# A change to a kernel

A Trainium2 kernel in raw Bass. Each change is traced through the code before it is run; then its result is given, and at the end why.

## The inputs

From the reference program:

~~~python
kernel_name = 'mk_adaln_d2_jaxref_r8_474e20'
~~~

The reference program's inputs, by name, type and shape:

~~~text
L0_attn_hidden_states: float32 [8, 256, 256]
L0_attn_W_DKV_w: float32 [64, 256]
L0_attn_W_DKV_b: float32 [64]
L0_attn_W_UK_w: float32 [2048, 64]
L0_attn_W_UK_b: float32 [2048]
L0_attn_W_UV_w: float32 [2048, 64]
L0_attn_W_UV_b: float32 [2048]
L0_attn_W_KR_w: float32 [64, 128]
L0_attn_W_KR_b: float32 [64]
L0_attn_W_DQ_w: float32 [192, 256]
L0_attn_W_DQ_b: float32 [192]
L0_attn_W_UQ_w: float32 [2048, 192]
L0_attn_W_UQ_b: float32 [2048]
L0_attn_W_QR_w: float32 [64, 128]
L0_attn_W_QR_b: float32 [64]
L0_attn_W_O_w: float32 [256, 2048]
L0_attn_W_O_b: float32 [256]
L0_ffn_router_w: float32 [8, 256]
L0_ffn_gate_w: float32 [8, 688, 256]
L0_ffn_up_w: float32 [8, 688, 256]
L0_ffn_down_w: float32 [8, 256, 688]
L0_c: float32 [8, 256]
L0_wmod: float32 [256, 1536]
L1_attn_Wc: float32 [256, 64]
L1_attn_bc: float32 [64]
L1_attn_Wcq: float32 [64, 256]
L1_attn_bcq: float32 [256]
L1_attn_Wqr: float32 [64, 128]
L1_attn_bqr: float32 [128]
L1_attn_Wckv: float32 [256, 64]
L1_attn_bckv: float32 [64]
L1_attn_Wck: float32 [64, 256]
L1_attn_bck: float32 [256]
L1_attn_Wkr: float32 [256, 128]
L1_attn_bkr: float32 [128]
L1_attn_Wv: float32 [64, 256]
L1_attn_bv: float32 [256]
L1_attn_Wo: float32 [256, 256]
L1_attn_bo: float32 [256]
L1_ffn_gate_w: float32 [256, 8]
L1_ffn_w_gate_up: float32 [8, 256, 1024]
L1_ffn_w_down: float32 [8, 512, 256]
L1_ffn_shared_gate_up: float32 [256, 1024]
L1_ffn_shared_down: float32 [512, 256]
L1_c: float32 [8, 256]
L1_wmod: float32 [256, 1536]
~~~

## The kernel

This version passes the check below. Parts that the changes do not touch are left out, as marked.

~~~python
from contextlib import ExitStack
import numpy as np
import concourse.bass as bass
from concourse import mybir
F32 = mybir.dt.float32
U32 = mybir.dt.uint32
ALU = mybir.AluOpType
ACT = mybir.ActivationFunctionType
AX = mybir.AxisListType.X
P = 128
NBATCH, SEQ, HID = 8, 256, 256
TOK = NBATCH * SEQ
TILES = TOK // P
TPB = SEQ // P
HC = HID // P
NH = 16
QC, KVC, D0 = 192, 64, 128
# ... lines 18 to 24 stand in the diff
F0C = 6
F1C = 4
NSPARSE = (2 * TOK + NE * (P - 1)) // P
EPS = 1e-5
SA, CA, GA, SB, CB, GB = range(6)
CT_SA, CT_CA = 0, 2
class Sems:
    def __init__(self, nc, ctx):
        self.nc, self.all = nc, []
        ctx.callback(self.free)
    def free(self):
        self.nc.clear_and_free_semaphores(self.all)
        self.nc.all_engine_barrier()
    def __call__(self, name):
        self.all.append(self.nc.alloc_semaphore(name))
        return self.all[-1]
class Steps:
    def __init__(self, eng, sem):
        self.eng, self.sem, self.base, self.n = eng, sem, 0, 0
    def start(self, base):
        self.base, self.n = base, 0
    def done(self, ins):
        self.n += 1
        ins.then_inc(self.sem, 1)
        self.eng.wait_ge(self.sem, self.base + self.n)
ROW_STEPS = 6
def row_scales(dve, own, sb, var_ready, root_done):
    var, rstd, t = sb["var"][:], sb["rstd"][:], sb["root"][:]
    for k in range(TILES):
        ins = dve.bn_stats(sb["stats"][:, k, :], sb["x"][:, k, :])
    own.done(ins)
    for k in range(TILES):
        ins = dve.bn_aggr(sb["mv"][:, k, :], sb["stats"][:, k, :])
    own.done(ins)
    dve.tensor_scalar(var, sb["mv"][:, :, 1], EPS, None, ALU.add).then_inc(var_ready, 1)
    dve.wait_ge(root_done, 1)
    own.done(dve.reciprocal(rstd, t))
    own.done(dve.tensor_tensor(t, rstd, rstd, ALU.mult))
    own.done(dve.tensor_tensor(t, t, var, ALU.mult))
    own.done(dve.tensor_scalar(t, t, -0.5, 1.5, ALU.mult, ALU.add))
    dve.tensor_tensor(rstd, rstd, t, ALU.mult).then_inc(root_done, 1)
    dve.wait_ge(root_done, 2)
def row_roots(act, sb, var_ready, root_done):
    act.wait_ge(var_ready, 1)
    act.activation(sb["root"][:], sb["var"][:], ACT.Sqrt).then_inc(root_done, 1)
def row(buf, k):
    return buf[:, bass.ds(k, 1), :].rearrange("p o c -> p (o c)")
def normalise(dve, sb, tile, xn):
    return dve.tensor_scalar(xn, sb["x"][:, bass.ds(tile, 1), :].rearrange("p o c -> p (o c)"),
                             sb["mv"][:, bass.ds(tile, 1), 0], sb["rstd"][:, bass.ds(tile, 1)], ALU.subtract, ALU.mult)
def setup(nc, io, sb, modd, xs_dram):
    with ExitStack() as ctx:
        cT = ctx.enter_context(nc.sbuf_tensor("cT", [P, 2, HC, NBATCH], F32))
        wmod = ctx.enter_context(nc.sbuf_tensor("wmod", [P, 2, HC, 6 * HID], F32))
        mod = ctx.enter_context(nc.sbuf_tensor("mod", [NBATCH, 2, 6 * HID], F32))
        zero = ctx.enter_context(nc.sbuf_tensor("zero", [P, 4 * HID], F32))
        ps = ctx.enter_context(nc.psum_tensor("mod_ps", [P, 8, 512], F32))
        sem = Sems(nc, ctx)
        loaded, ident_loaded, zeroed, cleared = sem("su_loaded"), sem("su_ident"), sem("su_zeroed"), sem("su_cleared")
        silu_done, mod_ps_done, mod_rows, mod_cols_ps, mod_cols, stored, own_s = (
# ... lines 85 to 87 left out
        def _(sp):
            sp.dma_start(cT[:], io["cT"]).then_inc(loaded, 16)
            sp.dma_start(wmod[:], io["wmod"]).then_inc(loaded, 16)
            sp.dma_start(sb["ident"][:], io["ident"]).then_inc(ident_loaded, 16)
            sp.dma_start(sb["x"][:], io["x"].rearrange("(t p) c -> p t c", p=P)).then_inc(ident_loaded, 16)
# ... lines 93 to 107 left out
        def _(act):
            act.wait_ge(loaded, 32)
            act.activation(cT[:], cT[:], ACT.Silu).then_inc(silu_done, 1)
        @block.tensor
        def _(pe):
            pe.wait_ge(silu_done, 1)
            for l in range(2):
                for n in range(3):
                    for c in range(HC):
                        last = pe.matmul(ps[0:NBATCH, 3 * l + n, :], cT[:, l, c, :], wmod[:, l, c, n * 512:(n + 1) * 512],
                                         start=(c == 0), stop=(c == HC - 1))
            last.then_inc(mod_ps_done, 1)
            pe.wait_ge(ident_loaded, 32)
            pe.wait_ge(mod_rows, 1)
            for l in range(2):
                for j in range(4):
                    src = mod[:, l, j * P:(j + 1) * P]
                    last = pe.transpose(ps[:, 6, (l * 4 + j) * NBATCH:(l * 4 + j + 1) * NBATCH], src, sb["ident"][0:NBATCH, 0:NBATCH])
            last.then_inc(mod_cols_ps, 1)
        @block.vector
        def _(dve):
# ... lines 129 to 148 left out
            dve.tensor_copy(sb["modT"][:].rearrange("p l j b -> p (l j b)"), ps[:, 6, 0:2 * 4 * NBATCH]).then_inc(mod_cols, 1)
            dve.wait_ge(mod_cols, 1)
STEPS = 8
def attention0(nc, io, sb, modd):
    with ExitStack() as ctx:
# ... lines 154 to 156 left out
        wlat = s("wlat", [P, HC, QC + 2 * KVC])
        blat = s("blat", [P, 3])
# ... lines 159 to 161 left out
        bo = s("bo", [P, HID])
        ps = ctx.enter_context(nc.psum_tensor("l0_ps", [P, 8, 512], F32))
        ident = sb["ident"]
        var_ready, root_done, own_s, zeroed, ga_loaded, xn_ready, unit_ps, unit_sb = (
            q("var_ready"), q("root_done"), q("own"), q("zeroed"), q("ga_loaded"), q("xn_ready"), q("unit_ps"), q("unit_sb"))
        scores, max_ready, exp_done, prob_ready, pT_ps, pT_act, pT_dve, ctx_ps, ctx_sb, out_ps, out_read = (
            q("scores"), q("max_ready"), q("exp_done"), q("prob_ready"), q("pT_ps"), q("pT_act"), q("pT_dve"), q("ctx_ps"), q("ctx_sb"),
            q("out_ps"), q("out_read"))
        with ExitStack() as pre:
# ... lines 171 to 173 left out
            wuq, wuk, wuv, woT = t("wuq", [P, NH, QC]), t("wuk", [P, NH, KVC]), t("wuv", [P, NH, KVC]), t("woT", [P, NH, HID])
            bup, bo_row, ones = t("bup", [P, 2, NH]), t("bo_row", [1, 2, HID]), t("ones", [1, P])
            loaded, onesd, fold_ps, fold_sb, bias_row, bias_ps = r("pw_loaded"), r("pw_ones"), r("fold_ps"), r("fold_sb"), r("bias_row"), r("bias_ps")
            block = pre.enter_context(nc.Block())
            @block.sync
            def _(sp):
                for dst, name in ((wuq, "l0_wuq"), (wuk, "l0_wuk"), (wuv, "l0_wuv"), (woT, "l0_woT"), (bup, "l0_bup"),
                                  (wlat, "l0_wlat"), (blat, "l0_blat")):
                    sp.dma_start(dst[:], io[name]).then_inc(loaded, 16)
                sp.dma_start(bo_row[:, 0, :], io["l0_bo"]).then_inc(loaded, 16)
            @block.tensor
            def _(pe):
                pe.wait_ge(loaded, 16 * 8)
                for h in range(NH):
# ... lines 188 to 194 left out
                for h in range(NH):
                    r0, c0 = (h % 2) * KVC, (h // 2 % 2) * HID
                    pe.matmul(ps[r0:r0 + KVC, h // 4, c0:c0 + HID], wuv[:, h, :], woT[:, h, :], start=True, stop=True)
                for h in range(NH):
                    ins = pe.matmul(ps[0:1, 5, 0:HID], bup[:, 1, h:h + 1], woT[:, h, :], start=(h == 0), stop=(h == NH - 1))
                ins.then_inc(fold_ps, 1)
                pe.wait_ge(bias_row, 1)
                pe.matmul(ps[:, 6, 0:HID], ones[:], bo_row[:, 1, :], start=True, stop=True).then_inc(bias_ps, 1)
            @block.vector
            def _(dve):
                dve.memset(ones[:], 1.0).then_inc(onesd, 1)
                dve.wait_ge(fold_ps, 1)
                dve.tensor_copy(aq[:, 0, :].rearrange("p (b c) -> p b c", b=2), ps[:, 0:2, :])
                dve.tensor_copy(aqb[:], ps[:, 4, 0:NH // 2])
# ... lines 209 to 211 left out
                dve.wait_ge(onesd, 1)
                dve.wait_ge(loaded, 16 * 8)
                dve.tensor_tensor(bo_row[:, 1, :], ps[0:1, 5, 0:HID], bo_row[:, 0, :], ALU.add).then_inc(bias_row, 1)
                dve.wait_ge(bias_ps, 1)
                dve.tensor_copy(bo[:], ps[:, 6, 0:HID])
        hT = s("hT", [P, HC, SEQ])
        xn = s("xn", [P, TPB, HID])
# ... lines 219 to 221 left out
        qT = s("qT", [P, 2, NH // 2, SEQ])
# ... lines 223 to 225 left out
        ctxT = s("ctxT", [P, 2, NH // 2 * P])
        ga = s("ga", [P, NBATCH, HID])
        y = s("y", [P, HID])
        S = lambda st: ps[:, 2 * (st % 2):2 * (st % 2) + 2, :]
        C, O, U = ps[:, 6, 0:2 * P], ps[:, 6, 2 * P:2 * P + HID], ps[:, 7, :]
        block = ctx.enter_context(nc.Block())
        ACT_UNITS, DVE_UNITS = (0, 1, 5, 6, 7), (2, 3, 4)
        def batches(eng, batch):
            batch(0, 0, True, False)
            with eng.Fori(0, NBATCH // 2 - 1) as k:
                batch(2 * k + 1, 1, False, False)
                batch(2 * k + 2, 0, False, False)
            batch(NBATCH - 1, 1, False, True)
        @block.sync
        def _(sp):
            sp.dma_start(ga[:], modd[0:1, :, GA * HID:(GA + 1) * HID].to_broadcast([P, NBATCH, HID])).then_inc(ga_loaded, 16)
            sp.wait_ge(ga_loaded, 16)
# ... lines 243 to 249 stand in the diff
                    for t in range(TPB):
                        for c in range(HC):
                            ins = pe.transpose(U[:, c * SEQ + t * P:c * SEQ + (t + 1) * P], xn[:, t, c * P:(c + 1) * P], ident[:])
                elif u == 1:
                    for c in range(HC):
                        pe.matmul(U[:, 0:SEQ], wlat[:, c, 0:P], hT[:, c, :], start=(c == 0), stop=(c == HC - 1))
                    for c in range(HC):
                        ins = pe.matmul(U[0:QC - P, SEQ:2 * SEQ], wlat[:, c, P:QC], hT[:, c, :], start=(c == 0), stop=(c == HC - 1))
                elif u == 2:
                    for c in range(HC):
                        ins = pe.matmul(U[:, 0:SEQ], wlat[:, c, QC:QC + P], hT[:, c, :], start=(c == 0), stop=(c == HC - 1))
                elif u == 3:
                    for t in range(TPB):
                        ins = pe.transpose(U[:, t * KVC:(t + 1) * KVC], ckv[0:KVC, b, 0, t * P:(t + 1) * P], ident[0:KVC, 0:KVC])
# ... lines 264 to 270 left out
            def score(st, b):
# ... lines 272 to 274 left out
                ins.then_inc(scores, 1)
            def out(n, half):
                pe.wait_ge(ctx_sb, n + 1)
                for p in range(NH // 2):
                    ins = pe.matmul(O, ctxT[:, half, p * P:(p + 1) * P], wvo[:, p, :], start=(p == 0), stop=(p == NH // 2 - 1))
                ins.then_inc(out_ps, 1)
            def batch(i, b, first, last):
                for st in range(STEPS):
                    n = STEPS * i + st
                    pe.wait_ge(prob_ready, n + 1)
                    for j in range(4):
                        for k in range(TPB):
                            ins = pe.transpose(ps[:, 4 + j // 2, ((j % 2) * TPB + k) * P:((j % 2) * TPB + k + 1) * P],
                                               prob[:, st % 2, j, k * P:(k + 1) * P], ident[:])
                    ins.then_inc(pT_ps, 1)
                    if st % 4 == 0 and not (first and st == 0):
                        out(n - 1, 1 - st // 4)
                    if not (last and st + 2 >= STEPS):
# ... lines 293 to 298 stand in the diff
                        unit(i + 1, st, 1 - b)
                    pe.wait_ge(pT_act, n + 1)
                    pe.wait_ge(pT_dve, n + 1)
                    if not (first and st == 0):
                        pe.wait_ge(ctx_sb, n)
                    if st % 4 == 0 and not (first and st == 0):
                        pe.wait_ge(out_read, 2 * i + st // 4)
                    for j in range(4):
                        for k in range(TPB):
                            ins = pe.matmul(C[(j % 2) * KVC:(j % 2 + 1) * KVC, j // 2 * P:(j // 2 + 1) * P], ckvt[:, b, k, :],
                                            probT[:, j, k, :], start=(k == 0), stop=(k == TPB - 1))
# ... lines 310 to 315 stand in the diff
            score(1, 0)
            batches(pe, batch)
            out(STEPS * NBATCH - 1, 1)
        @block.scalar
        def _(act):
            def unit(i, u, b):
                act.wait_ge(unit_ps, STEPS * i + u + 1)
                if u == 0:
                    for c in range(HC):
                        ins = act.activation(hT[:, c, :], U[:, c * SEQ:(c + 1) * SEQ], ACT.Identity,
                                             scale=sb["modT"][:, 0, CT_CA + c, bass.ds(i, 1)], bias=sb["modT"][:, 0, CT_SA + c, bass.ds(i, 1)])
                elif u == 1:
                    act.activation(cq[:, 0, :], U[:, 0:SEQ], ACT.Identity, bias=blat[:, 0:1])
                    ins = act.activation(cq[0:QC - P, 1, :], U[0:QC - P, SEQ:2 * SEQ], ACT.Identity, bias=blat[0:QC - P, 1:2])
                else:
                    for n in range(2):
                        p = 2 * (u - 4) + n
                        ins = act.activation(qT[:, b, p, :], U[:, n * SEQ:(n + 1) * SEQ], ACT.Identity, bias=aqb[:, p:p + 1])
                ins.then_inc(unit_sb, 1)
            def exp(n, st):
                act.wait_ge(max_ready, n + 1)
                for j in range(4):
                    ins = act.activation(prob[:, st % 2, j, :], S(st)[:, j // 2, (j % 2) * SEQ:(j % 2 + 1) * SEQ], ACT.Exp,
                                         bias=mx[:, st % 2, j:j + 1], scale=SCALE0, accum_out=sums[:, st % 2, j:j + 1])
                ins.then_inc(exp_done, 1)
            def batch(i, b, first, last):
                for st in range(STEPS):
                    n = STEPS * i + st
                    act.wait_ge(pT_ps, n + 1)
                    act.activation(probT[:, 0:2, :, :].rearrange("p h k q -> p (h k q)"), ps[:, 4, :], ACT.Copy).then_inc(pT_act, 1)
                    if not (last and st + 2 >= STEPS):
                        exp(n + 2, st)
                    if not last and st in ACT_UNITS:
                        unit(i + 1, st, 1 - b)
            row_roots(act, sb, var_ready, root_done)
            for u in ACT_UNITS:
                unit(0, u, 0)
            exp(0, 0)
            exp(1, 1)
            batches(act, batch)
        @block.vector
        def _(dve):
            own = Steps(dve, own_s)
            def rows(i):
                for t in range(TPB):
                    ins = normalise(dve, sb, TPB * i + t, xn[:, t, :])
                ins.then_inc(xn_ready, 1)
            def unit(i, u, b):
                dve.wait_ge(unit_ps, STEPS * i + u + 1)
                if u == 2:
                    for h in range(2):
                        r = slice(h * KVC, (h + 1) * KVC)
                        ins = dve.tensor_scalar(ckv[r, b, h, :], U[r, 0:SEQ], blat[r, 2:3], None, ALU.add)
                elif u == 3:
                    ins = dve.tensor_copy(ckvt[:, b, :, :].rearrange("p t c -> p (t c)"), U[:, 0:TPB * KVC])
                else:
                    for n in range(2):
                        p = 2 * (u - 4) + n
                        ins = dve.tensor_scalar(qT[:, b, p, :], U[:, n * SEQ:(n + 1) * SEQ], aqb[:, p:p + 1], None, ALU.add)
                ins.then_inc(unit_sb, 1)
            def maxima(n, st):
                dve.wait_ge(scores, n + 1)
                own.done(dve.tensor_reduce(mx[:, st % 2, :], S(st).rearrange("p b (h k) -> p (b h) k", h=2), AX, ALU.max))
                dve.tensor_scalar(mx[:, st % 2, :], mx[:, st % 2, :], -SCALE0, None, ALU.mult).then_inc(max_ready, 1)
            def divide(n, st):
                dve.wait_ge(exp_done, n + 1)
                own.done(dve.reciprocal(rinv[:, st % 2, :], sums[:, st % 2, :]))
                for j in range(4):
                    ins = dve.tensor_scalar(prob[:, st % 2, j, :], prob[:, st % 2, j, :], rinv[:, st % 2, j:j + 1], None, ALU.mult)
# ... lines 385 to 388 left out
            def add_bias(tile):
                dve.wait_ge(out_ps, tile + 1)
                dve.tensor_tensor(y[:], O, bo[:], ALU.add).then_inc(out_read, 1)
            def residual(tile, i):
                x = row(sb["x"], tile)
                dve.wait_ge(out_read, tile + 1)
                own.done(dve.tensor_tensor(y[:], y[:], row(ga, i), ALU.mult))
                dve.tensor_tensor(x, x, y[:], ALU.add)
            def batch(i, b, first, last):
                if not first:
                    own.start(before + per_batch * (i - 1))
                for st in range(STEPS):
                    n = STEPS * i + st
                    if not (first and st == 0):
                        context(n - 1, st - 1)
                    if st == 0 and not last:
# ... lines 405 to 407 left out
                    if not (last and st == STEPS - 1):
                        divide(n + 1, st + 1)
                    finished = st % 4 == 0 and not (first and st == 0)
# ... lines 411 to 413 left out
                    if not (last and st + 2 >= STEPS):
# ... lines 415 to 417 left out
                    if not last and st in DVE_UNITS:
                        unit(i + 1, st, 1 - b)
                if not first:
                    assert last or own.n == per_batch, own.n
            dve.memset(ckv[:], 0.0).then_inc(zeroed, 1)
            row_scales(dve, own, sb, var_ready, root_done)
# ... lines 424 to 429 left out
            maxima(1, 1)
            divide(0, 0)
            per_batch = 2 * STEPS + 2
            before = own.n + per_batch - 1
            batches(dve, batch)
            context(STEPS * NBATCH - 1, STEPS - 1)
            add_bias(TILES - 1)
            residual(TILES - 1, NBATCH - 1)
def attention1(nc, io, sb, modd):
    with ExitStack() as ctx:
        s = lambda n, shape: ctx.enter_context(nc.sbuf_tensor(f"l1_{n}", shape, F32))
        sems = Sems(nc, ctx)
        q = lambda n: sems(f"l1_{n}")
        wlat = s("wlat", [P, HC, P])
# ... lines 444 to 538 stand in the diff
                                         scale=sb["modT"][:, 1, CT_CA + c, bass.ds(b, 1)], bias=sb["modT"][:, 1, CT_SA + c, bass.ds(b, 1)])
# ... lines 540 to 638 stand in the diff
    shared = TILES if l else 0
    nt = NSPARSE + shared
    FP = FC * P
    half = F // 2
    with ExitStack() as ctx:
        s = lambda n, shape, dt=F32: ctx.enter_context(nc.sbuf_tensor(f"m{l}_{n}", shape, dt))
        sems = Sems(nc, ctx)
        q = lambda n: sems(f"m{l}_{n}")
        wg, wu = s("wg", [P, HC, ne, F]), s("wu", [P, HC, ne, F])
        wd = s("wd", [P, ne * FC, HID])
        pos = s("pos", [P, 2, TILES], U32)
        prob = s("prob", [P, 2, TILES])
        eid = s("eid", [1, nt], U32)
        w_loaded = q("w_loaded")
        with ExitStack() as rc:
            t_ = lambda n, shape, dt=F32: rc.enter_context(nc.sbuf_tensor(f"r{l}_{n}", shape, dt))
# ... lines 655 to 660 left out
            var_ready, root_done = r("var_ready"), r("root_done")
            hT = t_("hT", [P, 2, HC, P])
# ... lines 663 to 671 left out
            ps = rc.enter_context(nc.psum_tensor(f"r{l}_ps", [P, 8, 512], F32))
            mods, shared_sent = [r("mods0"), r("mods1")], r("shared_sent")
            own_s, loaded, mods_free, h_ready, hT_ps, hT_sb, logits, masks, ranks, diff, e2, pos_ready, sent = (
                r("own"), r("loaded"), r("mods_free"), r("h_ready"), r("hT_ps"), r("hT_sb"), r("logits"), r("masks"),
# ... lines 676 to 678 left out
            def _(sp):
                sp.dma_start(wr[:], io[f"l{l}_wr"]).then_inc(loaded, 16)
                sp.dma_start(cst[:, 0:2 * P + 96], io["cst"]).then_inc(loaded, 16)
                sp.dma_start(wd[:], io[f"l{l}_wd"]).then_inc(w_loaded, 16)
                sp.dma_start(wg[:], io[f"l{l}_wg"]).then_inc(w_loaded, 16)
                sp.dma_start(wu[:], io[f"l{l}_wu"]).then_inc(w_loaded, 16)
# ... lines 685 to 691 left out
            def _(act):
                row_roots(act, sb, var_ready, root_done)
                with act.Fori(0, NBATCH) as i:
                    for t in range(TPB):
                        act.wait_ge(hT_ps, TPB * i + t + 1)
                        act.activation(hT[:, t, :, :].rearrange("p c q -> p (c q)"), ps[:, t, 0:HID], ACT.Copy).then_inc(hT_sb, 1)
                act.wait_ge(diff, 1)
                act.activation(sm[:, 3, :], sm[:, 2, :], ACT.Exp).then_inc(e2, 1)
            @block.tensor
            def _(pe):
                pe.wait_ge(loaded, 32)
                with pe.Fori(0, NBATCH) as i:
                    for t in range(TPB):
                        pe.wait_ge(h_ready, TPB * i + t + 1)
                        pe.wait_ge(hT_sb, TPB * i + t + 1)
                        for c in range(HC):
                            ins = pe.transpose(ps[:, t, c * P:(c + 1) * P], hcur[:, t, c * P:(c + 1) * P], sb["ident"][:])
                        ins.then_inc(hT_ps, 1)
                        pe.wait_ge(hT_sb, TPB * i + t + 3)
                        for c in range(HC):
                            ins = pe.matmul(ps[:, 2, bass.ds((TPB * i + t) * NE, NE)], hT[:, t, c, :], wr[:, c, :], start=(c == 0), stop=(c == HC - 1))
# ... lines 713 to 718 left out
            def _(dve):
                own = Steps(dve, own_s)
                dve.memset(rk[:, 0, :, :], 0.0).then_inc(mods_free, 2)
                dve.memset(rk[:, 1, :, :], 0.0).then_inc(hT_sb, 2)
                dve.wait_ge(loaded, 32)
                row_scales(dve, own, sb, var_ready, root_done)
                per = TPB * 2 * 2
                with dve.Fori(0, NBATCH // 2) as i:
                    own.start(per * i + ROW_STEPS)
                    for u in range(2):
                        dve.wait_ge(mods[u], 16 * i + 16)
                        for t in range(TPB):
# ... lines 731 to 734 left out
                            dve.wait_ge(hT_sb, tile + 1)
# ... lines 736 to 754 left out
                dve.tensor_tensor(v(4), v(2), v(3), ALU.add).then_inc(masks, 1)
                dve.tensor_tensor(sm[:, 2, :], sm[:, 1, :], sm[:, 0, :], ALU.subtract).then_inc(diff, 1)
# ... lines 757 to 794 left out
            def _(pool):
                with pool.Fori(0, NBATCH // 2) as i:
                    for u in range(2):
                        pool.wait_ge(mods_free, 2 * i + u + 1)
                        pool.dma_start(modb[:, u, :, :].rearrange("p k c -> p (k c)"),
                                       modd[l, bass.ds(2 * i + u, 1), SB * HID:(CB + 1) * HID].to_broadcast([P, 2 * HID])).then_inc(mods[u], 16)
# ... lines 801 to 806 left out
        with ExitStack() as ec:
            t_ = lambda n, shape, dt=F32: ec.enter_context(nc.sbuf_tensor(f"e{l}_{n}", shape, dt))
# ... lines 809 to 816 left out
            ps = ec.enter_context(nc.psum_tensor(f"e{l}_ps", [P, 8, 512], F32))
            pad_zero, x_loaded, xT_ps, xT_sb, g_ps, u_ps, silu_done, a_ready, aT_ps, aT_act, aT_dve, y_ps, y_sb, y_st = (
# ... lines 819 to 824 left out
            def _(sp):
# ... lines 826 to 830 left out
                with sp.Fori(0, (nt - 1) // 2) as i:
                    for u in (0, 1):
                        sp.wait_ge(xT_ps, 2 * i + u + 1)
                        load(2 * i + u + 2, u)
                        sp.wait_ge(y_sb, 2 * i + u + 2)
                        sp.dma_start(ys[bass.ds((2 * i + u) * P, P), :], yo[:, u, :]).then_inc(y_st[u], 16)
# ... lines 837 to 842 left out
            def _(pe):
                def rows(j, u, loads):
# ... lines 845 to 848 left out
                    ins.then_inc(xT_ps, 1)
# ... lines 850 to 859 left out
                def turn(j, u):
                    pe.wait_ge(a_ready, 2 * j + 4)
                    for k in range(FC):
                        ins = pe.transpose(ps[:, 4 + k // 4, (k % 4) * P:(k % 4 + 1) * P], a[:, u, k * P:(k + 1) * P], sb["ident"][:])
                    ins.then_inc(aT_ps, 1)
# ... lines 865 to 891 left out
            def _(act):
                def xt(j, u):
                    act.wait_ge(xT_ps, j + 1)
                    act.activation(xT[:, u, :, :].rearrange("p c q -> p (c q)"), ps[:, 6, 0:HID], ACT.Copy).then_inc(xT_sb, 1)
# ... lines 896 to 900 left out
                def at(j):
                    act.wait_ge(aT_ps, j + 1)
                    act.activation(aT[:, 0:NA, :].rearrange("p k q -> p (k q)"), ps[:, 4, 0:NA * P], ACT.Copy).then_inc(aT_act, 1)
# ... lines 904 to 915 left out
            def _(dve):
# ... lines 917 to 921 left out
                def mul(j, u):
                    for n in range(2):
                        dve.wait_ge(silu_done, 2 * j + n + 1)
                        dve.wait_ge(u_ps, 2 * j + n + 1)
                        dve.tensor_tensor(a[:, u, n * half:(n + 1) * half], sg[:, n * half:(n + 1) * half], ps[:, 2 + n, 0:half],
                                          ALU.mult).then_inc(a_ready, 1)
# ... lines 928 to 952 left out
        with ExitStack() as fc:
            t_ = lambda n, shape, dt=F32: fc.enter_context(nc.sbuf_tensor(f"c{l}_{n}", shape, dt))
# ... lines 955 to 961 left out
            gb_loaded, x_new, own_s, out_st = r("gb_loaded"), r("x_new"), r("own"), r("out_st")
            block = fc.enter_context(nc.Block())
            @block.sync
            def _(sp):
                sp.dma_start(gb[:], modd[l:l + 1, :, GB * HID:(GB + 1) * HID].to_broadcast([P, NBATCH, HID])).then_inc(gb_loaded, 16)
# ... lines 967 to 985 left out
            def _(dve):
                own = Steps(dve, own_s)
                dve.wait_ge(gb_loaded, 16)
                for t in range(TILES):
# ... lines 990 to 999 left out
                    dve.tensor_tensor(sb["x"][:, t, :], sb["x"][:, t, :], acc, ALU.add).then_inc(x_new, 1)
def program(nc, io, out):
    with ExitStack() as ctx:
        sb = {
            "x": ctx.enter_context(nc.sbuf_tensor("x_tok", [P, TILES, HID], F32)),
            "ident": ctx.enter_context(nc.sbuf_tensor("ident_sb", [P, P], F32)),
            "stats": ctx.enter_context(nc.sbuf_tensor("row_stats", [P, TILES, 6], F32)),
            "mv": ctx.enter_context(nc.sbuf_tensor("row_mv", [P, TILES, 2], F32)),
            "var": ctx.enter_context(nc.sbuf_tensor("row_var", [P, TILES], F32)),
            "root": ctx.enter_context(nc.sbuf_tensor("row_root", [P, TILES], F32)),
            "rstd": ctx.enter_context(nc.sbuf_tensor("row_rstd", [P, TILES], F32)),
            "modT": ctx.enter_context(nc.sbuf_tensor("modT", [P, 2, 4, NBATCH], F32)),
# ... lines 1012 to 1020 left out
def layout(i):
# ... lines 1022 to 1036 left out
    heads = lambda w: np.ascontiguousarray(w.reshape(NH, D0, -1).transpose(1, 0, 2))
# ... lines 1038 to 1057 left out
    wqkv = np.zeros((P, 896), f)
# ... lines 1059 to 1076 left out
def kernel(**inputs):
# ... lines 1078 to 1081 left out
    io = {k: nc.dram_tensor(f"in_{k}", v.shape, F32, kind="ExternalInput").ap() for k, v in arrays.items()}
# ... lines 1083 to 1086 left out
~~~

## The check

Each version is built for the chip and then run in the instruction-level simulator with its race detector on. The run must end, and the outputs must be finite and agree with the reference within bounds. A version can fail by a data race, a semaphore race, a deadlock, NaN or inf, wrong values, a read of memory that it has not written, or a refusal by the build. The simulator fills memory that was never written with NaN and refuses most reads of bytes that still belong to an earlier tile.

## Change 1, to the kernel above

~~~diff
--- before.py
+++ after.py
@@ -18,7 +18,7 @@
 SCALE0 = 1.0 / float(np.sqrt(D0))
 DH, DRH = 16, 8
 DQK = DH + DRH
-CH, POOL_S, POOL_V = 4, 1, 1
+POOL_S, POOL_V = 12, 11
 SCALE1 = 1.0 / float(np.sqrt(DH + DRH))
 NE = 8
 F0, F1 = 688, 512
@@ -243,7 +243,7 @@
         @block.tensor
         def _(pe):
             def unit(i, u, b):
-                if not (isinstance(i, int) and STEPS * i + u == 0):
+                if u != 3 and not (isinstance(i, int) and STEPS * i + u == 0):
                     pe.wait_ge(unit_sb, STEPS * i + u)
                 if u == 0:
                     pe.wait_ge(xn_ready, i + 1)
@@ -293,6 +293,8 @@
                         ahead = (st + 2) % STEPS
                         if ahead < 4:
                             pe.wait_ge(unit_sb, STEPS * (i + (st + 2) // STEPS) + 4 + ahead + 1)
+                        if st == 3 and not last:
+                            pe.wait_ge(unit_sb, STEPS * (i + 1) + 3)
                         pe.wait_ge(exp_done, n + 1)
                         score(ahead, (b + (st + 2) // STEPS) % 2)
                     if not last:
@@ -310,6 +312,8 @@
                     ins.then_inc(ctx_ps, 1)
             pe.wait_ge(zeroed, 1)
             for u in range(STEPS):
+                if u == 3:
+                    pe.wait_ge(unit_sb, 3)
                 unit(0, u, 0)
             pe.wait_ge(unit_sb, STEPS)
             score(0, 0)
@@ -444,95 +448,109 @@
         blat = s("blat", [P, 1])
         wqkv = s("wqkv", [P, 384 + 512])
         wkr = s("wkr", [P, HC, P])
-        btok = s("btok", [P, 1024])
+        btok = s("btok", [1, 1024])
+        bo = s("bo", [1, HID])
+        ones = s("ones", [1, P])
         wo = s("wo", [P, HC, HID])
         rope = s("rope", [P, 2, TPB, DRH])
-        bo = s("bo", [P, HID])
         ga = s("ga", [P, NBATCH, HID])
         shift = s("shift", [P, TILES])
         xn = s("xn", [P, HID])
         hT = s("hT", [P, HC, P])
         cT = s("cT", [P, P])
-        qk = s("qk", [P, 2, NH, DQK])
+        raw = s("raw", [P, 2, 2 * NH, DRH])
+        qk = s("qk", [P, 2, 2, NH, DQK])
         rt = s("rt", [P, 2, 2 * NH, DRH])
-        v = s("v", [P, DH, NH])
-        prod = s("prod", [P, CH, NH // CH, NH * DQK])
-        sc = s("sc", [P, NH, NH])
+        v = s("v", [P, TILES, DH, NH])
+        sprod = s("sprod", [P, 2, NH, NH * DQK])
+        vprod = s("vprod", [P, NH, DH * NH])
+        sc = s("sc", [P, 2, NH, NH])
         red = s("red", [P, 3, NH])
-        o = s("o", [P, NH, DH])
+        o = s("o", [P, NH * DH])
         oT = s("oT", [P, HC, P])
         y = s("y", [P, HID])
         ps = ctx.enter_context(nc.psum_tensor("l1_ps", [P, 8, 512], F32))
-        var_ready, root_done, shift_ready, loaded, own_s, pool_own = (
-            q("var_ready"), q("root_done"), q("shift_ready"), q("loaded"), q("own"), q("pool_own"))
-        xn_ready, xT_ps, hT_sb, lat_ps, lat_sb, tok_ps, tok_read, qk_ready = (
-            q("xn_ready"), q("xT_ps"), q("hT_sb"), q("lat_ps"), q("lat_sb"), q("tok_ps"), q("tok_read"), q("qk_ready"))
-        s_prod, s_red, sc_ready, exp_done, p_ready, v_prod, o_ready, oT_ps, oT_sb, out_ps, out_read = (
-            q("s_prod"), q("s_red"), q("sc_ready"), q("exp_done"), q("p_ready"), q("v_prod"), q("o_ready"), q("oT_ps"), q("oT_sb"),
-            q("out_ps"), q("out_read"))
+        var_ready, root_done, shift_ready, loaded, own_s, onesd = (
+            q("var_ready"), q("root_done"), q("shift_ready"), q("loaded"), q("own"), q("ones"))
+        xn_ready, xT_ps, hT_sb, lat_ps, lat_sb, tok_ps, tok_sb, qk_ready = (
+            q("xn_ready"), q("xT_ps"), q("hT_sb"), q("lat_ps"), q("lat_sb"), q("tok_ps"), q("tok_sb"), q("qk_ready"))
+        pool_sprod, dve_sprod, sc_ready, exp_done, p_ready, pool_vprod, o_ready, oT_ps, oT_sb, out_ps, out_read = (
+            q("pool_sprod"), q("dve_sprod"), q("sc_ready"), q("exp_done"), q("p_ready"), q("pool_vprod"), q("o_ready"), q("oT_ps"),
+            q("oT_sb"), q("out_ps"), q("out_read"))
         block = ctx.enter_context(nc.Block())
         LOADS = 9
         ident = sb["ident"]
-        HG = NH // CH
-        def pipeline(eng, first, both, last):
-            first(0)
-            with eng.Fori(0, TILES // 2 - 1) as i:
-                both(2 * i, 0, i)
-                both(2 * i + 1, 1, i)
-            both(TILES - 2, 0, NBATCH - 1)
-            last(TILES - 1)
-        def score_product(eng, c):
-            return eng.tensor_tensor(prod[:, c, :, :].rearrange("p i (j d) -> p i j d", j=NH),
-                                     qk[:, 0, c * HG:(c + 1) * HG, :].rearrange("p i (o d) -> p i o d", o=1).to_broadcast([P, HG, NH, DQK]),
-                                     qk[:, 1, :, :].rearrange("p (o j) d -> p o j d", o=1).to_broadcast([P, HG, NH, DQK]), ALU.mult)
-        def value_product(eng, c):
-            return eng.tensor_tensor(prod[:, c, :, 0:DH * NH].rearrange("p i (d j) -> p i d j", d=DH),
-                                     sc[:, c * HG:(c + 1) * HG, :].rearrange("p i (o j) -> p i o j", o=1).to_broadcast([P, HG, DH, NH]),
-                                     v[:].rearrange("p (o d) j -> p o d j", o=1).to_broadcast([P, HG, DH, NH]), ALU.mult)
+        def tiles(eng, turn):
+            for t in (0, 1):
+                turn(t, t, 0, t == 0, TILES)
+            with eng.Fori(1, TILES // 2 - 2) as i:
+                turn(2 * i, 0, i, False, TILES)
+                turn(2 * i + 1, 1, i, False, TILES)
+            for t in range(TILES - 4, TILES):
+                turn(t, t % 2, t // 2, False, TILES - 1 - t)
+        def score_product(eng, u, a, b):
+            n = b - a
+            return eng.tensor_tensor(sprod[:, u, a:b, :].rearrange("p i (j d) -> p i j d", j=NH),
+                                     qk[:, u, 0, a:b, :].rearrange("p i (o d) -> p i o d", o=1).to_broadcast([P, n, NH, DQK]),
+                                     qk[:, u, 1, :, :].rearrange("p (o j) d -> p o j d", o=1).to_broadcast([P, n, NH, DQK]), ALU.mult)
+        def value_product(eng, t, u, a, b):
+            n = b - a
+            return eng.tensor_tensor(vprod[:, a:b, :].rearrange("p i (d j) -> p i d j", d=DH),
+                                     sc[:, u, a:b, :].rearrange("p i (o j) -> p i o j", o=1).to_broadcast([P, n, DH, NH]),
+                                     v[:, bass.ds(t, 1), :, :].to_broadcast([P, n, DH, NH]), ALU.mult)
         @block.sync
         def _(sp):
-            for dst, name in ((wlat, "l1_wlat"), (blat, "l1_blat"), (wqkv, "l1_wqkv"), (wkr, "l1_wkr"), (wo, "l1_wo"), (rope, "l1_rope")):
+            for dst, name in ((wlat, "l1_wlat"), (blat, "l1_blat"), (wqkv, "l1_wqkv"), (wkr, "l1_wkr"), (wo, "l1_wo"), (rope, "l1_rope"),
+                              (btok, "l1_btok"), (bo, "l1_bo")):
                 sp.dma_start(dst[:], io[name]).then_inc(loaded, 16)
-            sp.dma_start(btok[:], io["l1_btok"].to_broadcast([P, 1024])).then_inc(loaded, 16)
-            sp.dma_start(bo[:], io["l1_bo"].to_broadcast([P, HID])).then_inc(loaded, 16)
             sp.dma_start(ga[:], modd[1:2, :, GA * HID:(GA + 1) * HID].to_broadcast([P, NBATCH, HID])).then_inc(loaded, 16)
         @block.tensor
         def _(pe):
             def front(t, u):
+                bank = 2 + 2 * u
                 pe.wait_ge(xn_ready, t + 1)
                 for c in range(HC):
                     ins = pe.transpose(ps[:, 0, c * P:(c + 1) * P], xn[:, c * P:(c + 1) * P], ident[:])
                 ins.then_inc(xT_ps, 1)
+                if not isinstance(t, int) or t > 1:
+                    pe.wait_ge(tok_sb, t - 1)
+                for n in range(2):
+                    pe.matmul(ps[:, bank + n, :], ones[:], btok[:, n * 512:(n + 1) * 512], start=True, stop=False)
                 pe.wait_ge(hT_sb, t + 1)
                 for c in range(HC):
                     ins = pe.matmul(ps[:, 1, 0:P], wlat[:, c, :], hT[:, c, :], start=(c == 0), stop=(c == HC - 1))
                 ins.then_inc(lat_ps, 1)
-                pe.wait_ge(tok_read, t + 1)
                 for c in range(HC):
-                    pe.matmul(ps[:, 2 + 2 * u, 384:512], hT[:, c, :], wkr[:, c, :], start=(c == 0), stop=(c == HC - 1))
+                    pe.matmul(ps[:, bank, 384:512], hT[:, c, :], wkr[:, c, :], start=False, stop=False)
                 pe.wait_ge(lat_sb, t + 1)
-                pe.matmul(ps[:, 2 + 2 * u, 0:384], cT[:], wqkv[:, 0:384], start=True, stop=True)
-                pe.matmul(ps[:, 3 + 2 * u, :], cT[:], wqkv[:, 384:896], start=True, stop=True).then_inc(tok_ps, 1)
-            def tail(t):
+                pe.matmul(ps[:, bank, 0:384], cT[:], wqkv[:, 0:384], start=False, stop=True)
+                pe.matmul(ps[:, bank + 1, :], cT[:], wqkv[:, 384:896], start=False, stop=True).then_inc(tok_ps, 1)
+            def tail(t, first):
                 pe.wait_ge(o_ready, t + 1)
                 for c in range(HC):
-                    ins = pe.transpose(ps[:, 6, c * P:(c + 1) * P], o[:, c * (NH // HC):(c + 1) * (NH // HC), :].rearrange("p i d -> p (i d)"), ident[:])
+                    ins = pe.transpose(ps[:, 6, c * P:(c + 1) * P], o[:, c * P:(c + 1) * P], ident[:])
                 ins.then_inc(oT_ps, 1)
+                if not first:
+                    pe.wait_ge(out_read, t)
+                pe.matmul(ps[:, 7, 0:HID], ones[:], bo[:], start=True, stop=False)
                 pe.wait_ge(oT_sb, t + 1)
-                pe.wait_ge(out_read, t + 1)
                 for c in range(HC):
-                    ins = pe.matmul(ps[:, 7, 0:HID], oT[:, c, :], wo[:, c, :], start=(c == 0), stop=(c == HC - 1))
+                    ins = pe.matmul(ps[:, 7, 0:HID], oT[:, c, :], wo[:, c, :], start=False, stop=(c == HC - 1))
                 ins.then_inc(out_ps, 1)
-            def both(t, u, b):
-                front(t + 1, 1 - u)
-                tail(t)
+            def turn(t, u, i, first, left):
+                if left >= 3:
+                    front(t + 3, 1 - u)
+                tail(t, first)
             pe.wait_ge(loaded, 16 * LOADS)
-            pipeline(pe, lambda t: front(t, 0), both, tail)
+            pe.wait_ge(onesd, 1)
+            for t in range(3):
+                front(t, t % 2)
+            tiles(pe, turn)
         @block.scalar
         def _(act):
-            def front(t, b):
-                act.activation(xn[:], sb["x"][:, bass.ds(t, 1), :].rearrange("p o c -> p (o c)"), ACT.Identity,
-                               scale=sb["rstd"][:, bass.ds(t, 1)], bias=shift[:, bass.ds(t, 1)]).then_inc(xn_ready, 1)
+            def front(t, u, b):
+                act.activation(xn[:], row(sb["x"], t), ACT.Identity, scale=sb["rstd"][:, bass.ds(t, 1)],
+                               bias=shift[:, bass.ds(t, 1)]).then_inc(xn_ready, 1)
                 act.wait_ge(xT_ps, t + 1)
                 for c in range(HC):
                     ins = act.activation(hT[:, c, :], ps[:, 0, c * P:(c + 1) * P], ACT.Identity,
@@ -540,99 +558,113 @@
                 ins.then_inc(hT_sb, 1)
                 act.wait_ge(lat_ps, t + 1)
                 act.activation(cT[:], ps[:, 1, 0:P], ACT.Identity, bias=blat[:]).then_inc(lat_sb, 1)
-            def middle(t):
+                act.wait_ge(tok_ps, t + 1)
+                if not isinstance(t, int) or t > 1:
+                    act.wait_ge(pool_sprod, t - 1)
+                    act.wait_ge(dve_sprod, t - 1)
+                bank = 2 + 2 * u
+                heads = lambda a: a.rearrange("p (h d) -> p h d", h=NH)
+                act.activation(qk[:, u, 0, :, 0:DH], heads(ps[:, bank, 0:256]), ACT.Copy)
+                act.activation(raw[:, u, :, :].rearrange("p h d -> p (h d)"), ps[:, bank, 256:512], ACT.Copy)
+                act.activation(qk[:, u, 1, :, 0:DH], heads(ps[:, bank + 1, 0:256]), ACT.Copy)
+                act.activation(v[:, bass.ds(t, 1), :, :].rearrange("p o d j -> p j (o d)"), heads(ps[:, bank + 1, 256:512]),
+                               ACT.Copy).then_inc(tok_sb, 1)
+            def exp(t, u):
                 act.wait_ge(sc_ready, t + 1)
-                act.activation(sc[:], sc[:], ACT.Exp, scale=SCALE1).then_inc(exp_done, 1)
-            def tail(t):
-                act.wait_ge(oT_ps, t + 2)
+                act.activation(sc[:, u, :, :], sc[:, u, :, :], ACT.Exp, scale=SCALE1).then_inc(exp_done, 1)
+            def turn(t, u, i, first, left):
+                if left >= 3:
+                    front(t + 3, 1 - u, i + (u + 3) // 2)
+                if left >= 1:
+                    exp(t + 1, 1 - u)
+                act.wait_ge(oT_ps, t + 1)
                 act.activation(oT[:].rearrange("p c q -> p (c q)"), ps[:, 6, 0:HID], ACT.Copy).then_inc(oT_sb, 1)
-            def both(t, u, b):
-                middle(t)
-                front(t + 1, b + u)
-                tail(t)
-            def last(t):
-                middle(t)
-                tail(t)
             act.wait_ge(loaded, 16 * LOADS)
             row_roots(act, sb, var_ready, root_done)
             act.wait_ge(shift_ready, 1)
-            pipeline(act, lambda t: front(t, 0), both, last)
+            for t in range(3):
+                front(t, t % 2, t // 2)
+            exp(0, 0)
+            tiles(act, turn)
         @block.gpsimd
         def _(pool):
-            with pool.Fori(0, TILES) as t:
+            def scores(t, u):
                 pool.wait_ge(qk_ready, t + 1)
-                for c in range(POOL_S):
-                    score_product(pool, c).then_inc(s_prod, 1)
+                if not isinstance(t, int) or t > 1:
+                    pool.wait_ge(sc_ready, t - 1)
+                score_product(pool, u, NH - POOL_S, NH).then_inc(pool_sprod, 1)
+            def turn(t, u, i, first, left):
                 pool.wait_ge(p_ready, t + 1)
-                for c in range(POOL_V):
-                    value_product(pool, c).then_inc(v_prod, 1)
+                value_product(pool, t, u, NH - POOL_V, NH).then_inc(pool_vprod, 1)
+                if left >= 2:
+                    scores(t + 2, u)
+            scores(0, 0)
+            scores(1, 1)
+            tiles(pool, turn)
         @block.vector
         def _(dve):
             own = Steps(dve, own_s)
-            per_tile = 6 + (CH > POOL_S) + (CH > POOL_V) + 1
+            def rotate(t, u):
+                dve.wait_ge(tok_sb, t + 1)
+                r = raw[:, u, :, :]
+                table = lambda n, a, b: rope[:, n, u:u + 1, a:b].to_broadcast([P, 2 * NH, b - a])
+                hf = DRH // 2
+                dve.tensor_tensor(rt[:, 0, :, :], r, table(0, 0, DRH), ALU.mult)
+                dve.tensor_tensor(rt[:, 1, :, 0:hf], r[:, :, hf:DRH], table(1, 0, hf), ALU.mult)
+                own.done(dve.tensor_tensor(rt[:, 1, :, hf:DRH], r[:, :, 0:hf], table(1, hf, DRH), ALU.mult))
+                dve.tensor_tensor(qk[:, u, :, :, DH:DQK].rearrange("p n h d -> p (n h) d"), rt[:, 0, :, :], rt[:, 1, :, :],
+                                  ALU.add).then_inc(qk_ready, 1)
+                dve.wait_ge(qk_ready, t + 1)
+                score_product(dve, u, 0, NH - POOL_S).then_inc(dve_sprod, 1)
+            def scores(t, u):
+                dve.wait_ge(dve_sprod, t + 1)
+                dve.wait_ge(pool_sprod, t + 1)
+                own.done(dve.tensor_reduce(sc[:, u, :, :], sprod[:, u, :, :].rearrange("p i (j d) -> p i j d", j=NH), AX, ALU.add))
+                own.done(dve.tensor_reduce(red[:, 0, :], sc[:, u, :, :], AX, ALU.max))
+                dve.tensor_tensor(sc[:, u, :, :], sc[:, u, :, :], each(0), ALU.subtract).then_inc(sc_ready, 1)
+            each = lambda k: red[:, k, :].rearrange("p (i o) -> p i o", o=1).to_broadcast([P, NH, NH])
+            def probabilities(t, u):
+                dve.wait_ge(exp_done, t + 1)
+                own.done(dve.tensor_reduce(red[:, 1, :], sc[:, u, :, :], AX, ALU.add))
+                own.done(dve.reciprocal(red[:, 2, :], red[:, 1, :]))
+                dve.tensor_tensor(sc[:, u, :, :], sc[:, u, :, :], each(2), ALU.mult).then_inc(p_ready, 1)
+            def values(t, u, first):
+                dve.wait_ge(p_ready, t + 1)
+                own.done(value_product(dve, t, u, 0, NH - POOL_V))
+                dve.wait_ge(pool_vprod, t + 1)
+                if not first:
+                    dve.wait_ge(oT_ps, t)
+                dve.tensor_reduce(o[:], vprod[:].rearrange("p i (d j) -> p (i d) j", d=DH), AX, ALU.add).then_inc(o_ready, 1)
             def output(t, b):
-                x = sb["x"][:, bass.ds(t, 1), :].rearrange("p o c -> p (o c)")
+                x = row(sb["x"], t)
                 dve.wait_ge(out_ps, t + 1)
-                dve.tensor_tensor(y[:], ps[:, 7, 0:HID], bo[:], ALU.add).then_inc(out_read, 1)
-                dve.wait_ge(out_read, t + 2)
-                own.done(dve.tensor_tensor(y[:], y[:], ga[:, bass.ds(b, 1), :].rearrange("p o c -> p (o c)"), ALU.mult))
+                dve.tensor_tensor(y[:], ps[:, 7, 0:HID], row(ga, b), ALU.mult).then_inc(out_read, 1)
+                dve.wait_ge(out_read, t + 1)
                 dve.tensor_tensor(x, x, y[:], ALU.add)
-            def heavy(t, u, pending):
-                own.start(ROW_STEPS if pending is None else per_tile * t + ROW_STEPS - 1)
-                bank = 2 + 2 * u
-                dve.wait_ge(tok_ps, t + 1)
-                heads = lambda a, w: a.rearrange("p (h d) -> p h d", d=w)
-                dve.tensor_tensor(qk[:, 0, :, 0:DH], heads(ps[:, bank, 0:256], DH), heads(btok[:, 0:256], DH), ALU.add)
-                dve.tensor_tensor(qk[:, :, :, DH:DQK], ps[:, bank, 256:512].rearrange("p (n h d) -> p n h d", n=2, d=DRH),
-                                  btok[:, 256:512].rearrange("p (n h d) -> p n h d", n=2, d=DRH), ALU.add)
-                dve.tensor_tensor(qk[:, 1, :, 0:DH], heads(ps[:, bank + 1, 0:256], DH), heads(btok[:, 512:768], DH), ALU.add)
-                own.done(dve.tensor_tensor(v[:].rearrange("p d j -> p j d"), heads(ps[:, bank + 1, 256:512], DH), heads(btok[:, 768:1024], DH), ALU.add))
-                r = qk[:].rearrange("p n h d -> p (n h) d")[:, :, DH:DQK]
-                cs = lambda n, a, b: rope[:, n, u:u + 1, a:b].to_broadcast([P, 2 * NH, b - a])
-                hf = DRH // 2
-                dve.tensor_tensor(rt[:, 0, :, :], r, cs(0, 0, DRH), ALU.mult)
-                dve.tensor_tensor(rt[:, 1, :, 0:hf], r[:, :, hf:DRH], cs(1, 0, hf), ALU.mult).then_inc(tok_read, 1)
-                own.done(dve.tensor_tensor(rt[:, 1, :, hf:DRH], r[:, :, 0:hf], cs(1, hf, DRH), ALU.mult))
-                own_ins = dve.tensor_tensor(r, rt[:, 0, :, :], rt[:, 1, :, :], ALU.add)
-                own_ins.then_inc(qk_ready, 1)
-                dve.wait_ge(qk_ready, t + 1)
-                for c in range(POOL_S, CH):
-                    ins = score_product(dve, c)
-                if POOL_S < CH:
-                    own.done(ins)
-                if pending is not None:
-                    output(*pending)
-                for c in [*range(POOL_S, CH), *range(POOL_S)]:
-                    if c < POOL_S:
-                        dve.wait_ge(s_prod, POOL_S * t + c + 1)
-                    ins = dve.tensor_reduce(sc[:, c * HG:(c + 1) * HG, :], prod[:, c, :, :].rearrange("p i (j d) -> p i j d", j=NH), AX, ALU.add)
-                own.done(ins)
-                row = lambda k: red[:, k, :].rearrange("p (i o) -> p i o", o=1).to_broadcast([P, NH, NH])
-                own.done(dve.tensor_reduce(red[:, 0, :], sc[:], AX, ALU.max))
-                dve.tensor_tensor(sc[:], sc[:], row(0), ALU.subtract).then_inc(sc_ready, 1)
-                dve.wait_ge(exp_done, t + 1)
-                own.done(dve.tensor_reduce(red[:, 1, :], sc[:], AX, ALU.add))
-                own.done(dve.reciprocal(red[:, 2, :], red[:, 1, :]))
-                dve.tensor_tensor(sc[:], sc[:], row(2), ALU.mult).then_inc(p_ready, 1)
-                dve.wait_ge(p_ready, t + 1)
-                for c in range(POOL_V, CH):
-                    ins = value_product(dve, c)
-                if POOL_V < CH:
-                    own.done(ins)
-                dve.wait_ge(oT_ps, t + 1)
-                for c in [*range(POOL_V, CH), *range(POOL_V)]:
-                    if c < POOL_V:
-                        dve.wait_ge(v_prod, POOL_V * t + c + 1)
-                    ins = dve.tensor_reduce(o[:, c * HG:(c + 1) * HG, :], prod[:, c, :, 0:DH * NH].rearrange("p i (d j) -> p i d j", d=DH), AX, ALU.add)
-                ins.then_inc(o_ready, 1)
-                assert own.n == per_tile - (pending is None), own.n
-            dve.memset(prod[:, 0, 0, 0:1], 0.0).then_inc(tok_read, 2)
-            dve.memset(prod[:, 0, 0, 1:2], 0.0).then_inc(out_read, 1)
-            dve.memset(prod[:, 0, 0, 2:3], 0.0).then_inc(oT_ps, 1)
+            def turn(t, u, i, first, left):
+                if left > 0:
+                    own.start(before + 6 * t)
+                if left >= 2:
+                    rotate(t + 2, u)
+                if not first:
+                    output(t - 1, i - (1 - u))
+                if left >= 1:
+                    scores(t + 1, 1 - u)
+                values(t, u, first)
+                if left >= 1:
+                    probabilities(t + 1, 1 - u)
+                assert left < 2 or own.n == 6, own.n
+            dve.memset(ones[:], 1.0).then_inc(onesd, 1)
             dve.wait_ge(loaded, 16 * LOADS)
             row_scales(dve, own, sb, var_ready, root_done)
             dve.scalar_tensor_tensor(shift[:], sb["mv"][:, :, 0], -1.0, sb["rstd"][:], ALU.mult, ALU.mult).then_inc(shift_ready, 1)
-            pipeline(dve, lambda t: heavy(t, 0, None), lambda t, u, b: heavy(t + 1, 1 - u, (t, b)), lambda t: output(t, NBATCH - 1))
+            rotate(0, 0)
+            rotate(1, 1)
+            scores(0, 0)
+            probabilities(0, 0)
+            before = own.n
+            tiles(dve, turn)
+            output(TILES - 1, NBATCH - 1)
 def mixture(nc, io, sb, modd, l, xs, ys, out):
     F, FC = ((F0, F0C), (F1, F1C))[l]
     ne = NE + l
~~~

### Trace

1. Hunks in order.
- Constants: `CH` goes; `POOL_S, POOL_V = 12, 11` become head counts.
- PE `unit` in attention0 skips its `unit_sb` wait for u 3; a wait for `STEPS * (i + 1) + 3` is added at st 3 of `batch`, and one for 3 in the prologue.
- attention1 buffers: `btok`, `bo` become one row, `ones` and `raw` are new, `qk`, `sprod`, `sc` get two slots, `v` 16 slots, `vprod` is separate.
- attention1 semaphores: `tok_read`, `s_prod`, `s_red`, `v_prod`, `pool_own` go; `onesd`, `tok_sb`, `pool_sprod`, `dve_sprod`, `pool_vprod` come.
- Loop: `tiles` replaces `pipeline`.
- PE: bias goes in through K=1 matmuls in banks 2 to 5 and 7; fronts run three tiles ahead.
- ACT empties banks 2 to 5; Pool and DVE split heads; DVE is cut into rotate, scores, probabilities, values, output.

2. attention0: can unit 3 transpose `ckv` or overwrite bank 7 too soon? `unit(i + 1, 3, 1 - b)` is issued at st 3, after `if st == 3 and not last: pe.wait_ge(unit_sb, STEPS * (i + 1) + 3)`. The enclosing test is `not (last and st + 2 >= STEPS)`, always true at st 3 (5 < 8). The value is the removed one, only earlier. Deadlock? Unit 2 is issued by PE at st 2, and DVE performs it at the end of its own st 2. Its printed needs there (`context(n - 1)`, `divide(n + 1)`) come from PE work of st 2 or earlier. Lines 405 to 417 are partly left out. The prologue waits for 3 before unit 3. Closed.

3. Space. New l1 bytes per partition: sprod 49152, v 16384, vprod 16384, qk 6144, ga 8192, btok 4096, wqkv 3584, the rest about 18 KiB: near 122 KB, plus near 18 KB of shared tensors printed. Far below 208 KiB.

4. Loads. `LOADS = 9`: eight names in the loop plus `ga` is nine, 144 increments, and PE and ACT wait for 16 * 9. `btok[:]` [1,1024] takes `io["l1_btok"]`, which the removed line broadcast to [P,1024], so one row fits. `ones` is memset by DVE, and PE waits `onesd`.

5. Loop coverage. `tiles`: t = 0, 1, then i = 1..5 gives t = 2..11, then 12..15. PE and ACT fronts: prologue 0, 1, 2, then `front(t + 3)` while left >= 3; t = 12 gives 15. Pool scores: 0, 1, then t + 2 to t = 13. DVE rotates likewise; scores and probabilities 0, then t + 1 to t = 14. Sixteen each.
Batch indices: `i + (u + 3) // 2` at t = 5 (i 2, u 1) is 4, and (5+3)//2 = 4. `i - (1 - u)` at t = 4 is 1 = 3//2. Right.

6. PSUM accumulation. `pe.matmul(ps[:, bank + n, :], ones[:], btok..., start=True, stop=False)` covers all 512 columns and sets the bits. Then `wkr` adds to 384:512 and `wqkv` to 0:384 and to bank + 1, all `start=False`. The Trainium skill's PSUM page says a matmul without the first flag adds where the bit is set, and that the last flag has no effect, so columns 384:512 never having `stop=True` changes no value. Bank 7 has the same shape. Column order of `btok` (q, both rope parts, k, v) matches the removed DVE adds.

7. Bank reuse. Is bank 2 rewritten for t = 2 while ACT reads tile 0? `pe.wait_ge(tok_sb, t - 1)` gives 1; tile 0's last ACT read increments `tok_sb` to 1, and that engine's queue is strict FIFO. At t = 15 it is 14, tile 13. Bank 0: PE waited `hT_sb` for the previous tile. Bank 1: `lat_sb`. Bank 6: `oT_sb`. Bank 7: `pe.wait_ge(out_read, t)`, counted by output(t - 1). No two engines meet in one bank.

8. `qk`, `raw` reuse. ACT for tile t waits `pool_sprod >= t - 1` and `dve_sprod >= t - 1`, both products of tile t - 2. The rotation that read `raw` of t - 2 lies before `dve_sprod` and was closed by `own.done`. DVE's rope write into `qk[u]` follows `tok_sb`, hence the same waits. Pool sees ACT's columns through `qk_ready`, which DVE raises after waiting `tok_sb`.

9. `sprod`. Pool writes heads 4..15, DVE 0..3: all sixteen. Pool tile t waits `sc_ready >= t - 1`, so the reduction of t - 2 has ended (`own.done` precedes it). DVE's own product for t comes in turn t - 2, after scores(t - 2) of turn t - 3. `scores` waits both product semaphores. `dve_sprod` may already be one higher, since rotate(t + 1) ran first; one in-order engine raises it, so t + 1 still means tile t.

10. `sc`. scores(t) overwrites slot u in turn t - 1; Pool's reading for t - 2 was awaited by `dve.wait_ge(pool_vprod, t + 1)` in values(t - 2). ACT's exponential lies between `sc_ready` and `exp_done`.

11. `vprod` has one slot. Can Pool's product for t + 1 overwrite heads 5..15 during DVE's reduction for t? Pool waits `p_ready >= t + 2`. That increment is in probabilities(t + 1), issued after `values(t, ...)` in the same turn, with two completed `own.done` steps between. DVE's queue is strict FIFO, and the engine page has a following op start only once the pipe empties, so the reduction has ended. `v` is never reused. DVE writes heads 0..4.

12. `o`, `oT`, `y`. `dve.wait_ge(oT_ps, t)` guards `o`. ACT writes `oT(t)` after `oT_ps >= t + 1`, raised by transposes behind tail(t - 1)'s matmuls, and matmuls complete in program order. `y` is awaited through `out_read >= t + 1`, DVE's own increment.

13. Step counts. `before` = 6 (row scales) + 2 rotations + 2 + 2 = 12. Each turn has 1 + 2 + 1 + 2 = 6. At t = 13 the rotation of 15 still runs, so the assertion holds. At t = 14 there are 5, giving 12 + 84 + 5 = 101; t = 15 does not restart and waits 102, the true total.

14. Deadlock, middle turn t. PE front(t + 3) needs `xn_ready` from ACT's turn t, and ACT then needs that front's `tok_ps`; its `pool_sprod` and `dve_sprod` t + 2 come from turn t - 1 of Pool and DVE. DVE rotate(t + 2) needs ACT's turn t - 1; output(t - 1) needs PE tail(t - 1). ACT exp(t + 1) needs scores(t + 1), which stands before DVE's wait for `exp_done`. Pool's vprod(t) needs `p_ready` t + 1 from turn t - 1; scores(t + 2) needs rotate(t + 2). No cycle. First trip: ACT front(2) needs Pool and DVE products of tile 0, which need only front(0). Closed.

15. Operands. Pool touches only `sprod`, `vprod`, `qk`, `sc`, `v`, all SBUF. `p o d j -> p j (o d)` merges (16 * 16 = 256), as does `p n h d -> p (n h) d` (16 * 24 = 384). `row` now resolves to the module function, and `each` is bound before its first call.

16. Weighing. No fault found. The riskiest new access is Pool's write of the single `vprod` behind DVE's reduction, closed by `pool.wait_ge(p_ready, t + 1)` with DVE order. A little doubt stays over bank columns without `stop=True`. The forecast is a pass.

Verdict before the run: it passes the check (chance of passing: 87 in 100).

### Result

The version passed the check.

## Why change 1 passed

A near version deadlocked:

~~~text
DeadlockException: Deadlock detected!
simulate(): machine quiescent with 22 timeline(s) still parked — deadlock:
  The program has branches, so an instruction said to be still to come may never run.
  Core 0: DVE is stuck at I-5059 (EventSemaphore, just before kernel.py:633): l1_own (Sem104) is 102 and must be >= 103. Everything found on this core that adds to it has run; DVE I-5056 (TensorTensor, kernel.py:494) is the last in program order.
[cut]
~~~

From that version to this one:

~~~diff
--- before.py
+++ after.py
@@ -244,5 +244,5 @@
         def _(pe):
             def unit(i, u, b):
-                if not (isinstance(i, int) and STEPS * i + u == 0):
+                if u != 3 and not (isinstance(i, int) and STEPS * i + u == 0):
                     pe.wait_ge(unit_sb, STEPS * i + u)
                 if u == 0:
@@ -294,4 +294,6 @@
                         if ahead < 4:
                             pe.wait_ge(unit_sb, STEPS * (i + (st + 2) // STEPS) + 4 + ahead + 1)
+                        if st == 3 and not last:
+                            pe.wait_ge(unit_sb, STEPS * (i + 1) + 3)
                         pe.wait_ge(exp_done, n + 1)
                         score(ahead, (b + (st + 2) // STEPS) % 2)
@@ -311,4 +313,6 @@
             pe.wait_ge(zeroed, 1)
             for u in range(STEPS):
+                if u == 3:
+                    pe.wait_ge(unit_sb, 3)
                 unit(0, u, 0)
             pe.wait_ge(unit_sb, STEPS)
@@ -639,5 +643,6 @@
                 dve.tensor_tensor(x, x, y[:], ALU.add)
             def turn(t, u, i, first, left):
-                own.start(before + 6 * t)
+                if left > 0:
+                    own.start(before + 6 * t)
                 if left >= 2:
                     rotate(t + 2, u)
~~~

The easiest place to break is the hand-kept count in DVE's `turn` of `attention1`. `own.start(before + 6 * t)` holds only if every earlier turn made six `own.done` calls.

`before` is 12: six in `row_scales`, two rotations, two in `scores`, two in `probabilities`. Turns 0 to 13 make 1 + 2 + 1 + 2 = 6 each, reaching 96. Turn 14 has `left` 1, skips `rotate`, makes 5 and reaches 101. Turn 15 makes one call, in `values`, so the true total is 102.

The near version restarts at t = 15 with base 12 + 90 = 102, so that call waits for 103. Its message says this: "l1_own (Sem104) is 102 and must be >= 103", DVE stuck at I-5059, last adder I-5056, a TensorTensor, which fits `value_product`.

`if left > 0:` skips that restart. The base stays 12 + 84 = 96, `n` goes from 5 to 6, and the wait is for 102. The assertion `left < 2 or own.n == 6` does not test turn 14, so it would not have caught this.

The deciding rule comes from the code of `Steps`: a wait above the total of increments never ends. The message confirms it.

On a chip. No chip run of this version is shown, and a pass in the simulator leaves that open.

The trace in hindsight. The forecast was right. Step 13 decided it: its 12, 84, 5, 101 and 102 recount correctly, and the near run shows 102 against the wrong 103.

Step 11 is false in "a following op start only once the pipe empties": the Trainium skill's VectorE page adds that a next op that is not held starts earlier. What remains there is strict FIFO order and the two `own.done` waits before `p_ready`.

Step 2 leaned partly on left-out lines of the DVE batch. The pass settles, for the checker only, the doubt over bank columns 384:512 without `stop=True`.

To carry over. When a software-pipelined loop keeps semaphore targets as base plus a fixed count per turn, recount the short last turns where work is skipped, and check that the next turn's base equals the true total.
